# A change to a kernel

A Trainium2 kernel in raw Bass. Each change is traced through the code before it is run; then its result is given, and at the end why.

## The inputs

From the reference program:

~~~python
kernel_name = 'mk_decoder_postln_d2_seqx_r4_9d2732'
~~~

The reference program's inputs, by name, type and shape:

~~~text
x: float32 [4, 512, 256]
ctx_512: float32 [4, 1601, 128]
L0_attn_in_proj_weight: float32 [768, 256]
L0_attn_in_proj_bias: float32 [768]
L0_attn_out_proj_weight: float32 [256, 256]
L0_attn_out_proj_bias: float32 [256]
L0_xattn_Wq: float32 [256, 256]
L0_xattn_bq: float32 [256]
L0_xattn_Wk: float32 [128, 256]
L0_xattn_bk: float32 [256]
L0_xattn_Wv: float32 [128, 256]
L0_xattn_bv: float32 [256]
L0_ffn_w_router: float32 [16, 256]
L0_ffn_gate_up_proj: float32 [16, 256, 1024]
L0_ffn_down_proj: float32 [16, 512, 256]
L0_ffn_w_gate: float32 [512, 256]
L0_ffn_w_up: float32 [512, 256]
L0_ffn_w_down: float32 [256, 512]
L1_attn_wq_w: float32 [256, 256]
L1_attn_wq_b: float32 [256]
L1_attn_wk_w: float32 [256, 256]
L1_attn_wk_b: float32 [256]
L1_attn_wv_w: float32 [256, 256]
L1_attn_wv_b: float32 [256]
L1_attn_wo_w: float32 [256, 256]
L1_attn_wo_b: float32 [256]
L1_xattn_Wq: float32 [256, 256]
L1_xattn_bq: float32 [256]
L1_xattn_Wk: float32 [128, 256]
L1_xattn_bk: float32 [256]
L1_xattn_Wv: float32 [128, 256]
L1_xattn_bv: float32 [256]
L1_xattn_Wo: float32 [256, 256]
L1_xattn_bo: float32 [256]
L1_ffn_Wq: float32 [256, 256]
L1_ffn_routers: float32 [255, 256]
L1_ffn_leaf_keys: float32 [256, 256]
L1_ffn_leaf_values: float32 [256, 256]
L1_ffn_Wout_w: float32 [256, 256]
L1_ffn_Wout_b: float32 [256]
~~~

## The kernel

This version passes the check below. Parts that the changes do not touch are left out, as marked.

~~~python
from contextlib import ExitStack
import numpy as np
import concourse.bass as bass
from concourse import mybir
F32 = mybir.dt.float32
BF16 = mybir.dt.bfloat16
I32 = mybir.dt.int32
ALU = mybir.AluOpType
ACT = mybir.ActivationFunctionType
AX = mybir.AxisListType.X
P = 128
B, L, D = 4, 512, 256
N = B * L
T = N // P
TB = L // P
KD = D // P
H, HD = 16, 16
CTX, CD = 1601, 128
CT = -(-CTX // P)
E, F = 16, 512
FC = F // P
BANK = 512
EPS = 1e-5
SCALE = HD ** -0.5
G = 4
GROUPS = B * H // G
VW = 32
K_PARTS = (0, 1, 2, 0, 1, 0)
Q_PARTS = (0, 0, 0, 1, 1, 2)
QK_ROWS = HD * len(K_PARTS)
# ... lines 31 to 37 left out
class Tail:
    def __init__(self, env, c, name, banks, tiles, kc, behind=0, inputs=True):
        self.env, self.tiles, self.kc, self.banks, self.behind = env, tiles, kc, banks, behind
        self.tc = tc = len(tiles(0))
        self.ring = ring = TB // tc
        self.shared = banks[0] == banks[2]
        sb, sem = env.alloc(c)
# ... lines 45 to 62 left out
    def ps(self, which, c):
        width = 2 * BANK // self.ring
# ... lines 65 to 105 left out
    def dve_sum(self, dve, c, biased=True):
# ... lines 107 to 110 left out
        dve.tensor_tensor(self.r[:, c % self.ring, :, :], self.ps(1, c).rearrange("p (t n) -> p t n", t=self.tc),
                          self.x_chunk(c), ALU.add).then_inc(self.s_r, 1)
    def dve_stats(self, dve, c, ready=None):
# ... lines 114 to 122 left out
        dve.tensor_scalar(self.ve[:, u, :], self.mv[:, u, :, 1], EPS, None, ALU.add).then_inc(self.s_ve, 1)
# ... lines 124 to 143 left out
    def act_out(self, act, c):
# ... lines 145 to 147 left out
        width = self.tc * P
        for k in range(KD):
            last = act.activation(xT[:, k], self.ps(2, c)[:, k * width:(k + 1) * width].rearrange("p (t n) -> p t n", n=P),
                                  ACT.Copy)
        last.then_inc(self.s_xT, 1)
def slot_runs(slots):
    runs = []
    for i, j in enumerate(slots):
# ... lines 156 to 161 left out
    return runs
class Split:
    def __init__(self, env, c, name, width, bias, dst, slots, ring, rope=None, width_of=None):
        self.env, self.width, self.bias, self.dst, self.rope, self.ring = env, width, bias, dst, rope, ring
# ... lines 166 to 177 stand in the diff
        self.s_hi = sem(name + "_hi")
        self.s_rest = sem(name + "_rest")
        self.s_mid = sem(name + "_mid")
        self.s_lo = sem(name + "_lo")
        self.s_out = [sem(f"{name}_out{u}") for u in range(ring)]
    def freed(self, pe, n):
        pe.wait_ge(self.s_rot if self.rope else self.s_rest, n + 1)
    def act_hi(self, act, n, ps):
        u = n % self.ring
        if n >= self.ring:
            act.wait_ge(self.s_out[u], 16 * self.per * (n // self.ring))
        if self.rope:
            act.wait_ge(self.s_whole, n + 1)
            act.activation(self.parts[:, u, 0, 0:self.width_of(n)], self.whole[:, u, :], ACT.Copy).then_inc(self.s_hi, 1)
        else:
            act.wait_ge(self.s_full, n + 1)
            act.activation(self.parts[:, u, 0, 0:self.width_of(n)], ps, ACT.Identity, bias=self.bias(n)).then_inc(self.s_hi, 1)
    def act_mid(self, act, n):
# ... lines 196 to 206 stand in the diff
        u = n % self.ring
        dve.wait_ge(self.s_hi, n + 1)
        if n >= self.ring:
            dve.wait_ge(self.s_lo, n - self.ring + 1)
        if self.rope:
            dve.tensor_tensor(self.rest[:, u, 0:self.width_of(n)], self.whole[:, u, :], self.parts[:, u, 0, 0:self.width_of(n)],
                              ALU.subtract).then_inc(self.s_rest, 1)
        else:
            dve.scalar_tensor_tensor(self.rest[:, u, 0:self.width_of(n)], ps, self.bias(n), self.parts[:, u, 0, 0:self.width_of(n)],
                                     ALU.add, ALU.subtract).then_inc(self.s_rest, 1)
    def pool_whole(self, pool, n):
        u = n % self.ring
# ... lines 219 to 225 stand in the diff
        pool.tensor_tensor(self.parts[:, u, 2, 0:self.width_of(n)], self.rest[:, u, 0:self.width_of(n)], self.parts[:, u, 1, 0:self.width_of(n)],
                           ALU.subtract).then_inc(self.s_lo, 1)
    def sp_out(self, sp, n):
        sp.wait_ge(self.s_lo, n + 1)
        dst = self.dst(n)
        for s0, slots, j, same in slot_runs(self.slots(n)):
            src = self.parts[:, n % self.ring, j:j + (1 if same else slots), 0:self.width_of(n)]
            if same:
                src = src.to_broadcast([P, slots, self.width_of(n)])
            sp.dma_start(dst[:, s0:s0 + slots, :], src).then_inc(self.s_out[n % self.ring], 16)
    def sp_end(self, sp, blocks):
        for u in range(self.ring):
            sp.wait_ge(self.s_out[u], 16 * self.per * ((blocks - u + self.ring - 1) // self.ring))
class Values:
    def __init__(self, env, c, name, items, bias, dst):
        self.env, self.items, self.bias, self.dst = env, items, bias, dst
        sb, sem = env.alloc(c)
        self.v = sb(name + "_v", [P, 2, 4, H * VW], F32)
        self.s_zero = sem(name + "_zero")
        self.s_ones = sem(name + "_ones")
        self.s_full = sem(name + "_vfull")
        self.s_read = sem(name + "_vread")
        self.s_v = sem(name + "_v")
        self.s_out = [sem(f"{name}_vout{u}") for u in range(2)]
        self.sent = [0, 0]
        self.sent_before = []
        for n, (b, kts, rows) in enumerate(items):
            self.sent_before.append(self.sent[n % 2])
            self.sent[n % 2] += 16 * len(kts)
    def pool_init(self, pool):
# ... lines 256 to 258 left out
        pool.memset(v.rearrange("p (h w) -> p h w", w=VW)[:, :, HD:HD + 1], 1.0).then_inc(self.s_ones, 1)
    def dve_copy(self, dve, n, ps):
        b, kts, rows = self.items[n]
# ... lines 262 to 265 left out
        if n >= 2:
            dve.wait_ge(self.s_out[n % 2], self.sent_before[n])
        out = self.v[0:rows, n % 2, 0:k, :].rearrange("p k (h w) -> p (k h) w", w=VW)[:, :, 0:HD]
        src = ps[0:rows, 0:k * D].rearrange("p (k n) -> p k n", k=k)
# ... lines 270 to 272 left out
        last.then_inc(self.s_v, 1)
    def act_copy(self, act, n, ps):
        b, kts, rows = self.items[n]
# ... lines 276 to 279 left out
        if n >= 2:
            act.wait_ge(self.s_out[n % 2], self.sent_before[n])
        out = self.v[0:rows, n % 2, 0:k, :].rearrange("p k (h w) -> p (k h) w", w=VW)[:, :, 0:HD]
        act.activation(out, ps[0:rows, 0:k * D].rearrange("p (h d) -> p h d", d=HD), ACT.Copy).then_inc(self.s_read, 1)
    def pool_bias(self, pool, n):
        b, kts, rows = self.items[n]
# ... lines 286 to 289 left out
        last.then_inc(self.s_v, 1)
    def sp_out(self, sp, n):
        b, kts, rows = self.items[n]
        sp.wait_ge(self.s_v, n + 1)
        for i, kt in enumerate(kts):
            sp.dma_start(self.dst[b * G:(b + 1) * G, kt * P:kt * P + rows, :].rearrange("g p n -> p g n"),
                         self.v[0:rows, n % 2, i, :].rearrange("p (g n) -> p g n", g=G)).then_inc(self.s_out[n % 2], 16)
    def sp_end(self, sp):
        for u in range(2):
            sp.wait_ge(self.s_out[u], self.sent[u])
def l0_attn(nc, env):
# ... lines 301 to 310 left out
    with ExitStack() as c_:
        sb, sem = env.alloc(c_)
# ... lines 313 to 316 left out
        val = Values(env, c_, "xv", vitems, w["x_bv"], env.vx)
# ... lines 318 to 349 left out
        with nc.Block() as block:
            @block.sync
            def _(sp):
                sp.dma_start(env.cf[:, 0:CF_FIRST], env.d["cf"][:, 0:CF_FIRST]).then_inc(s_const, 16)
                for c in range(TB):
                    for k in range(KD):
                        sp.dma_start(env.xT[:, k, :].rearrange("p (s c n) -> p s c n", s=B, c=TB)[:, :, c, :],
                                     env.d["xT"].rearrange("(k p) (s c n) -> k c p s n", p=P, s=B, c=TB)[k][c]
                                     ).then_inc(s_xT[c], 16)
                for b in range(B):
                    sp.dma_start(env.ctxT[:, b * CTX:(b + 1) * CTX], env.d["ctxT"][:, b * CTX:(b + 1) * CTX]).then_inc(s_c[b], 16)
                    if b == 0:
                        sp.dma_start(env.x[:, :, :], env.d["x"].rearrange("(t p) n -> p t n", p=P)).then_inc(s_x, 16)
                sp.dma_start(env.cf[:, CF_FIRST:CF], env.d["cf"][:, CF_FIRST:CF]).then_inc(s_wc, 16)
                for p in range(PAIRS):
                    keys.sp_out(sp, p)
                    val.sp_out(sp, p)
                keys.sp_end(sp, PAIRS)
                val.sp_end(sp)
                sp.wait_ge(s_wc, 16 * (len(env.loads["c"]) + 1))
                sp.wait_ge(s_zd, 16 * -(-ETILES // ZR))
            @block.tensor
            def _(pe):
# ... lines 373 to 393 left out
                def pair(p):
# ... lines 395 to 405 left out
                    vb, kts, rows = vitems[p]
                    pe.wait_ge(s_c[vb], 16)
                    if p >= 1:
                        pe.wait_ge(val.s_read, p)
# ... lines 410 to 413 left out
                    last.then_inc(val.s_full, 1)
# ... lines 415 to 418 left out
                pe.wait_ge(s_wa, 16 * (len(env.loads["a"]) - 2))
# ... lines 420 to 440 left out
            def _(act):
                for n, (dst, src) in enumerate(env.loads["a"]):
                    act.dma_start(dst, src).then_inc(s_wa if n >= 2 else s_w0, 16)
                for dst, src in env.loads["c"]:
                    act.dma_start(dst, src).then_inc(s_wc, 16)
# ... lines 446 to 454 left out
                def pair(p):
                    if p == 0:
                        act.wait_ge(s_wa, 16 * (len(env.loads["a"]) - 2))
# ... lines 458 to 485 left out
            def _(pool):
# ... lines 487 to 494 left out
                pool.wait_ge(s_wa, 16 * (len(env.loads["a"]) - 2))
# ... lines 496 to 508 left out
            def _(dve):
# ... lines 510 to 568 left out
                dve.scalar_tensor_tensor(bparts[:, :], brow[:, 1, :], env.ident[0:3, 2:3], brow[:, 0, :],
                                         ALU.mult, ALU.add).then_inc(s_bp, 1)
# ... lines 571 to 573 left out
def l0_xattn(nc, env):
# ... lines 575 to 579 left out
    env.logits = M_PS[:, P:P + T * E]
    NQ = B * KD
    with ExitStack() as c_:
        sb, sem = env.alloc(c_)
# ... lines 584 to 602 left out
        s_q = sem("c0_q")
# ... lines 604 to 628 left out
        with nc.Block() as block:
            @block.sync
            def _(sp):
                full = (CT - 1) * P
                for b in range(B):
                    sp.dma_start(ctx_sb[:, b, 0:CT - 1, :],
                                 env.d["ctx"][b, 0:full, :].rearrange("(k p) n -> p k n", p=P)).then_inc(s_c[b], 16)
                    sp.dma_start(ctx_sb[0:ctx_rows(CT - 1), b, CT - 1, :], env.d["ctx"][b, full:CTX, :]).then_inc(s_c[b], 16)
            @block.tensor
            def _(pe):
                def half(n):
                    b, m = divmod(n, KD)
                    if n >= 4:
                        pe.wait_ge(s_q, n - 3)
# ... lines 643 to 646 left out
                def fold(b):
                    pe.wait_ge(s_q, KD * (b + 1))
# ... lines 649 to 654 left out
                def scores(t):
                    b = t // TB
                    pe.wait_ge(s_pr, t) if t >= 1 else pe.wait_ge(s_q, NQ)
# ... lines 658 to 664 left out
                def turn(t, n):
# ... lines 666 to 674 left out
                    for kt in range(k0, k1):
                        rows = ctx_rows(kt)
# ... lines 677 to 679 left out
                def values(t):
# ... lines 681 to 687 left out
                    for n, (k0, k1) in enumerate(ROUNDS):
                        pe.wait_ge(s_pTa, 2 * t + n + 1)
                        for kt in range(k0, k1):
                            rows = ctx_rows(kt)
# ... lines 692 to 737 left out
            def _(act):
                for n in range(NQ):
                    b, m = divmod(n, KD)
                    act.wait_ge(s_qps, n + 1)
                    act.activation(qT[:, m, b * L:(b + 1) * L], bank(n % 4), ACT.Identity,
                                   bias=w["c0_bq"][:, m:m + 1]).then_inc(s_q, 1)
                def turned(t, n):
# ... lines 745 to 750 left out
                    if n == 1:
                        rows = ctx_rows(CT - 1)
# ... lines 753 to 771 left out
            def _(pool):
                for t in range(T):
                    last = pool.tensor_tensor(env.x[:, t, :], env.x[:, t, :], w["c0_bv"], ALU.add)
                last.then_inc(s_xb, 1)
                for t in range(T):
                    pool.wait_ge(s_ve, t + 1)
                    pool.tensor_tensor(rstd[:, :], ve[:, :], env.mhalf[:, 0:1], ALU.pow).then_inc(s_rstd, 1)
            @block.vector
            def _(dve):
# ... lines 781 to 791 left out
                def shift(t):
                    dve.wait_ge(s_sps, t + 1)
                    dve.tensor_reduce(mxs[:, t:t + 1], S_PS[:, 0:CTX], AX, ALU.max).then_inc(s_mx, 1)
# ... lines 795 to 797 left out
                def norm(t):
# ... lines 799 to 803 left out
                    dve.scalar_tensor_tensor(r[:, t % 2, :], O_PS[:, 0:D], rinv[:, t:t + 1], env.x[:, t, :],
                                             ALU.mult, ALU.add).then_inc(s_r, 1)
# ... lines 806 to 808 left out
                    dve.tensor_scalar(ve[:, :], mv[:, 1:2], EPS, None, ALU.add).then_inc(s_ve, 1)
# ... lines 810 to 812 left out
                for b in range(B):
                    dve.wait_ge(s_fps, b + 1)
                    dve.tensor_copy(qk[:, b * L:(b + 1) * L], bank(4 + b % 2)).then_inc(s_f, 1)
# ... lines 816 to 818 left out
                for t in range(T + 2):
                    if 1 <= t <= T:
                        turned(t - 1)
                    if t < T:
# ... lines 823 to 829 stand in the diff
        sb, sem = env.alloc(c_)
        iota, thr, iota32 = env.iota16, env.thr16, env.iota32
        tiles = lambda c: list(range(c * TB, (c + 1) * TB))
        hT = sb("hT", [P, FC, N], F32)
        slot = sb("slot", [P, T], I32)
        xs = sb("xs", [P, T, D], F32)
# ... lines 836 to 850 left out
        silu = sb("silu", [P, 2, L], F32)
        items = [(c, f) for c in range(B) for f in range(FC)]
        ROUTE_ITEMS = 9
        def shared_pe(pe, n):
            c, f = items[n]
            if n == 0:
                pe.wait_ge(s_fw, 16 * len(env.loads["f"]))
# ... lines 858 to 877 left out
        with ExitStack() as c2:
# ... lines 879 to 897 left out
            with nc.Block() as block:
                @block.sync
                def _(sp):
                    for dst, src in env.loads["1"]:
                        sp.dma_start(dst, src).then_inc(s_l1, 16)
                    sp.wait_ge(s_l1, 16 * len(env.loads["1"]))
                @block.tensor
                def _(pe):
                    for n in range(2):
                        shared_pe(pe, n)
                    pe.wait_ge(s_cnt, 1)
                    pe.matmul(PS[:, BANK:BANK + E], env.tri, pre[:, T, :], start=True, stop=True)
                    pe.matmul(PS[:, BANK + E:BANK + 2 * E], env.ones, pre[:, T, :], start=True,
                              stop=True).then_inc(s_rank, 1)
                    for n in range(2, ROUTE_ITEMS):
                        shared_pe(pe, n)
                @block.scalar
                def _(act):
                    for dst, src in env.loads["f"]:
                        act.dma_start(dst, src).then_inc(s_fw, 16)
                    act.wait_ge(s_top, 1)
                    act.activation(en[:, :], top[:, :], ACT.Exp, scale=-1.0).then_inc(s_ex, 1)
                    for n in range(ROUTE_ITEMS):
                        shared_act(act, n)
                @block.gpsimd
                def _(pool):
                    pool.wait_ge(s_slot, 1)
                    for t in range(T):
                        pool.wait_ge(s_xs, t + 1)
                        pool.indirect_dma_start(out=env.xg, out_offset=bass.IndirectOffsetOnAxis(ap=slot[:, t:t + 1], axis=0),
                                                in_=xs[:, t, :], in_offset=None).then_inc(s_scat, 16)
                    pool.wait_ge(s_scat, 16 * T)
                @block.vector
                def _(dve):
# ... lines 932 to 955 left out
                    for t in range(T):
                        dve.tensor_scalar(xs[:, t, :], env.x[:, t, :], sg[:, t:t + 1], None, ALU.mult).then_inc(s_xs, 1)
# ... lines 958 to 973 left out
                    dve.tensor_copy(slot[:, :], sf[:, :]).then_inc(s_slot, 1)
# ... lines 975 to 981 left out
        with ExitStack() as c2:
            sb2, sem2 = env.alloc(c2)
# ... lines 984 to 1006 left out
            with nc.Block() as block:
# ... lines 1008 to 1127 left out
                def _(pool):
                    def out(j, u):
                        pool.wait_ge(s_y, j + 2)
                        pool.dma_start(env.yg_t[j], yt[:, u, :]).then_inc(s_yo[u], 16)
                    with pool.Fori(0, ETILES // R) as i:
                        for u in range(R):
                            out(i * R + u, u)
                    for j in range(ETILES // R * R, ETILES):
# ... lines 1136 to 1151 stand in the diff
            b, name, m = blocks[n]
            return w["s_b" + name][:, m:m + 1], w["s_b" + name][:, 1 - m:2 - m]
        def dst(n):
            b, name, m = blocks[n]
            return (env.qs if name == "q" else env.ks).rearrange("(b p m s) l -> b m p s l", b=B, p=P, m=KD)[b][m]
        sp_ = Split(env, c_, "sqk", L, bias, dst, lambda n: Q_PARTS if blocks[n][1] == "q" else K_PARTS, 4,
                    rope=lambda n: (env.cos, env.sin_neg if blocks[n][2] == 0 else env.sin))
        val = Values(env, c_, "sv", [(b, tuple(range(TB)), P) for b in range(B)], w["s_bv"], env.vs)
        pair = lambda item: PS[:, (4 + 2 * (item % 2)) * BANK:(6 + 2 * (item % 2)) * BANK]
        item_of = lambda n: 3 * (n // 4) + n % 4 // KD
        def item_free(pe, item):
            b, what = divmod(item - 2, 3)
            if b >= 0:
                pe.wait_ge(val.s_v, b + 1) if what == 2 else sp_.freed(pe, 4 * b + KD * what + 1)
        with nc.Block() as block:
            @block.gpsimd
            def _(pool):
                def gather(c):
                    for t in PAIR_TILES(c):
                        pool.indirect_dma_start(out=xs[:, t, :], out_offset=None, in_=env.yg,
                                                in_offset=bass.IndirectOffsetOnAxis(ap=slot[:, t:t + 1], axis=0)
                                                ).then_inc(s_ga[c], 16)
                for c in range(AHEAD):
                    gather(c)
                for c in range(STEPS):
                    if c < CHUNKS:
                        tail.pool_rstd(pool, c)
                    if c + AHEAD < CHUNKS:
                        gather(c + AHEAD)
                    if c == LAG - 2:
                        val.pool_init(pool)
                    for n in blocks_at(c):
                        sp_.pool_whole(pool, n)
                    for n in blocks_at(c - 1):
                        sp_.pool_lo(pool, n)
            @block.tensor
            def _(pe):
                for c in range(STEPS):
# ... lines 1190 to 1194 left out
                    for n in blocks_at(c):
# ... lines 1196 to 1202 left out
                        last.then_inc(sp_.s_full, 1)
                        if n % 4 == 3:
# ... lines 1205 to 1210 left out
                            last.then_inc(val.s_full, 1)
            @block.scalar
            def _(act):
                for c in range(STEPS):
                    if 2 <= c < CHUNKS + 2:
                        tail.act_out(act, c - 2)
                    for n in blocks_at(c - 1):
                        sp_.act_mid(act, n)
                    for n in blocks_at(c):
                        sp_.act_hi(act, n, None)
            @block.vector
            def _(dve):
                for c in range(STEPS):
                    if c < CHUNKS:
# ... lines 1225 to 1228 left out
                        dve.tensor_tensor(tail.r[:, u, :, :], tail.r[:, u, :, :], xs[:, 2 * c:2 * c + 2, :],
                                          ALU.add).then_inc(s_all, 1)
# ... lines 1231 to 1233 left out
                    if len(blocks_at(c - 1)) and blocks_at(c - 1)[-1] % 4 == 3:
                        b = blocks_at(c - 1)[-1] // 4
                        val.dve_copy(dve, b, pair(3 * b + 2))
                    for n in blocks_at(c):
                        m = blocks[n][2]
                        ps = pair(item_of(n))
                        sp_.dve_rot(dve, n, n - m + KD, ps[:, m * L:(m + 1) * L], ps[:, (1 - m) * L:(2 - m) * L])
                    for n in blocks_at(c - 1):
# ... lines 1242 to 1257 stand in the diff
    CUTS = -(-NK // BANK)
    KU = -(-NK // CUTS)
    units = [(h, qt, e) for h in range(G) for qt in range(TB) for e in range(CUTS)]
    keys_of = lambda qt, e: (0, (qt + 1) * P) if causal else (e * KU, min((e + 1) * KU, NK))
    R1 = 4
    U = len(units)
    EARLY = U // 2 + 2 * causal
    M_STEP = (U - EARLY) * STEPS // U + 3
    S1 = STEPS + 1
    def pos(g, n):
# ... lines 1268 to 1282 stand in the diff
        mx = sb(name + "_mx", [P, COLS], F32)
# ... lines 1284 to 1291 stand in the diff
        s_1free = sem(name + "_1free")
        s_step = sem(name + "_step")
        s_mh = sem(name + "_mh")
# ... lines 1295 to 1299 left out
        ring2 = lambda n: PS[:, (4 + n % R) * BANK:(5 + n % R) * BANK]
        O_PS = PS[:, 7 * BANK:8 * BANK]
        ONE = QK_ROWS
# ... lines 1303 to 1320 stand in the diff
                        sp.dma_start(Qst[ONE + e:ONE + e + 1, u, :, :].rearrange("p h (t n) -> p (h t) n", n=P),
# ... lines 1322 to 1334 stand in the diff
                        maxima(g * S1 + (1 + M_POS), (u + 1) % R)
                        reload(g, u)
                for g in range(ROUNDS * R, GROUPS - 1):
                    maxima(g * S1 + (1 + M_POS), (g + 1) % R)
                    if g + R < GROUPS:
                        reload(g, g % R)
            @block.gpsimd
            def _(pool):
                for u in range(R):
                    pool.memset(Kst[ONE:ONE + 2, u, :, :].rearrange("p h n -> p (h n)"), 1.0).then_inc(s_ones, 1)
            @block.tensor
            def _(pe):
                def unit(g, u, n, first):
                    if n == 0:
                        pe.wait_ge(s_k[u], 16 * KLOADS * (first + 1))
                        pe.wait_ge(s_q[u], 16 * (first + 1))
                    if n >= R1 or type(g) is not int or g:
# ... lines 1352 to 1355 left out
                    last = pe.matmul(o, Qst[0:QK_ROWS, u, h, qt * P:(qt + 1) * P], Kst[0:QK_ROWS, u, h, k0:k1],
# ... lines 1357 to 1381 left out
                def values(g, u, kt, first):
                    r = rows(kt)
                    if kt == 0:
                        pe.wait_ge(s_v[u], 16 * VLOADS * (first + 1))
                        pe.wait_ge(s_ot, g + 1)
                    pe.wait_ge(s_exp, g * S1 + (2 + pos(g, kt * G + G - 1)))
# ... lines 1388 to 1429 left out
            def _(act):
# ... lines 1431 to 1433 left out
                def output(g):
                    act.wait_ge(s_pv, g * KT + (R + KT))
                    act.activation(OT[:, bass.ds(g, 1), :].rearrange("p g n -> p (g n)"), O_PS, ACT.Copy).then_inc(s_ot, 1)
# ... lines 1437 to 1457 left out
                for g in range(ROUNDS * R + 1, GROUPS):
                    group(g, g % R, True, GROUPS - 1 - g)
                output(GROUPS - 1)
            @block.vector
            def _(dve):
                def maxima(g):
                    for n in range(U):
                        dve.wait_ge(s_1, g * U + (n + 1))
                        h, qt, e = units[n]
                        k0, k1 = keys_of(qt, e)
                        dve.tensor_reduce(part[:, h * TB + qt, e:e + 1], ring1(n)[:, 0:k1 - k0], AX, ALU.max).then_inc(s_1free, 1)
                    dve.wait_ge(s_1free, g * U + U)
                    dve.tensor_reduce(mx[:, :], part[:, :, :], AX, ALU.max).then_inc(s_step, 1)
                    dve.wait_ge(s_step, g * 2 + 1)
                    dve.tensor_scalar(mh[:, 0, :], mx[:, :], -1.0, None, ALU.mult).then_inc(s_step, 1)
                    dve.wait_ge(s_step, g * 2 + 2)
                    dve.scalar_tensor_tensor(mh[:, 1, :], mx[:, :], -1.0, mh[:, 0, :], ALU.mult, ALU.subtract).then_inc(s_mh, 1)
# ... lines 1475 to 1482 stand in the diff
        sb, sem = env.alloc(c_)
        tail = Tail(env, c_, name, (2, 4, 2), PAIR_TILES, KD, behind=3)
# ... lines 1485 to 1490 stand in the diff
        s_ops = sem(name + "_ops")
        s_rc = sem(name + "_rc")
        s_cx = sem(name + "_cx")
        with nc.Block() as block:
            @block.tensor
            def _(pe):
                def by_query(t):
# ... lines 1498 to 1500 left out
                    for g in range(G):
                        last = pe.transpose(PS[:, (t % 2) * BANK + g * P:(t % 2) * BANK + (g + 1) * P],
                                            OT[:, b * G + g, i * P:(i + 1) * P], env.ident)
                    last.then_inc(s_ops, 1)
                def query_block(n):
                    b, m = divmod(n, KD)
                    pe.wait_ge(tail.s_xT, TB // 2 * (b + 1))
                    if n >= 2:
                        sp_.freed(pe, n - 2)
                    for k in range(KD):
                        last = pe.matmul(Q_PS(n), w["x_wq"][:, k, m * P:(m + 1) * P], env.xT[:, k, b * L:(b + 1) * L],
                                         start=(k == 0), stop=(k == KD - 1))
                    last.then_inc(sp_.s_full, 1)
# ... lines 1514 to 1527 left out
            def _(act):
                for c in range(STEPS):
                    for n in blocks_at(c):
                        sp_.act_hi(act, n, Q_PS(n))
                    if 3 <= c < CHUNKS + 3:
                        tail.act_out(act, c - 3)
                    if c < CHUNKS:
                        tail.act_in(act, c)
                    for n in blocks_at(c):
                        sp_.act_mid(act, n)
            @block.gpsimd
            def _(pool):
                for c in range(STEPS):
                    if c < CHUNKS:
                        tail.pool_residual(pool, c, lambda t: bo)
                    if 1 <= c <= CHUNKS:
                        tail.pool_rstd(pool, c - 1)
                    for n in blocks_at(c):
                        sp_.pool_lo(pool, n)
            @block.vector
            def _(dve):
                def context(t):
# ... lines 1550 to 1553 left out
                    dve.reciprocal(rc[:, t % 2, :], o[:, :, HD:HD + 1].rearrange("p h n -> p (h n)")).then_inc(s_rc, 1)
                    dve.wait_ge(s_rc, t + 1)
                    dve.tensor_tensor(cx[:, t % 4, :].rearrange("p (h d) -> p h d", d=HD), o[:, :, 0:HD],
                                      rc[:, t % 2, :].unsqueeze(2).to_broadcast([P, H, HD]), ALU.mult).then_inc(s_cx, 1)
                for c in range(STEPS):
# ... lines 1559 to 1564 left out
                        tail.dve_sum(dve, c - 1)
                        tail.dve_stats(dve, c - 1)
                    for n in blocks_at(c):
                        sp_.dve_rest(dve, n, Q_PS(n))
# ... lines 1569 to 1577 stand in the diff
    NG = M - 1
    DEPTH = 8
    TC = 2
    with ExitStack() as c_:
        sb, sem = env.alloc(c_)
# ... lines 1583 to 1594 left out
        s_out = sem("d_out")
        with nc.Block() as block:
            @block.tensor
            def _(pe):
                for n, (a, b_, width) in enumerate((("d_wq", "d_rT", NG), ("d_lvT", "d_woT", D))):
# ... lines 1600 to 1645 left out
            def _(pool):
                for c in range(CHUNKS):
                    tail.pool_residual(pool, c, lambda t: w["d_bout"])
                for c in range(CHUNKS):
                    tail.pool_rstd(pool, c)
            @block.vector
            def _(dve):
# ... lines 1653 to 1657 left out
                def leaves(b):
# ... lines 1659 to 1662 left out
                    for level in range(1, DEPTH):
                        n = 1 << level
                        dst = leaf[:, b % 2, :, :] if level == DEPTH - 1 else lp[:, level % 2, :, 0:2 * n]
# ... lines 1666 to 1681 left out
            def _(sp):
                for c in range(CHUNKS):
                    sp.wait_ge(tail.s_xn, c + 1)
                    sp.dma_start(env.d["out"][c * TC * P:(c + 1) * TC * P, :].rearrange("(t p) n -> p t n", p=P),
                                 env.x[:, c * TC:(c + 1) * TC, :]).then_inc(s_out, 16)
                sp.wait_ge(s_out, 16 * CHUNKS)
CF = 5 * P + 2 * E + ETILES + 3 * L
CF_FIRST = 5 * P + 2 * E + ETILES
MATS = {
    "a0_in": (D, 3 * D, "a"), "a0_out": (D, D, "a"), "x_wk": (CD, D, "a"), "x_wv": (CD, D, "a"),
    "c0_wq": (D, D, "c"), "c0_wkT": (D, CD, "c"), "c0_wv": (CD, D, "c"), "f_router": (D, E, "c"),
# ... lines 1693 to 1701 stand in the diff
    env.d = d
    with ExitStack() as ctx:
        layer_sems = []
        def alloc(c):
            def sb(name, shape, dt):
                return c.enter_context(nc.sbuf_tensor(name, shape, dt))
            def sem(name, keep=False):
                handle = nc.alloc_semaphore(name)
                if not keep:
# ... lines 1711 to 1717 stand in the diff
        env.qx = scratch("qx", (B * H * QK_ROWS, L), BF16)
        env.vx = scratch("vx", (GROUPS, CTX, G * VW), F32)
        env.ks = scratch("ks", (B * H * QK_ROWS, L), BF16)
        env.qs = scratch("qs", (B * H * QK_ROWS, L), BF16)
        env.vs = scratch("vs", (GROUPS, L, G * VW), F32)
        env.xg = scratch("xg", (ETILES * P, D), F32)
        env.yg = scratch("yg", (ETILES * P, D), F32)
        env.xg_t = env.xg.rearrange("(j p) n -> j p n", p=P)
        env.yg_t = env.yg.rearrange("(j p) n -> j p n", p=P)
        env.gu_t, env.dn_t = d["f_gu"], d["f_dn"]
        psum = ctx.enter_context(nc.psum_tensor("psum", [P, 8 * BANK], F32))
        env.PS = psum[:, :]
        env.x = sb("x_sb", [P, T, D], F32)
        env.xT = sb("xT_sb", [P, KD, N], F32)
        env.cf = sb("cf_sb", [P, CF], F32)
        env.cb = sb("cb_sb", [P, 3 * P], BF16)
        mh = sb("mhalf", [P, TB], F32)
        env.mhalf = mh[:, :]
        at = 0
        parts = []
        for n in (P, P, P, P, P, E, E, ETILES, L, L, L):
            parts.append(env.cf[:, at:at + n])
# ... lines 1740 to 1746 stand in the diff
                if l == layer:
                    if k == P:
                        t = sbw(name + "_sb", [P, n], F32)
                        env.w[name] = t[:, :]
                        env.loads[layer].append((t[:, :], d[name]))
                    else:
                        t = sbw(name + "_sb", [P, k // P, n], F32)
                        env.w[name] = t
                        env.loads[layer].append((t[:, :, :], d[name].rearrange("(k p) n -> p k n", p=P)))
            if layer == "a":
                t = sbw("a0_bin_sb", [3, 3 * D], F32)
                env.w["a0_bin"] = t[:, :]
                env.loads[layer].insert(1, (t[:, :], d["a0_bin"].partition_broadcast(3)))
            for name, l in ROWS.items():
                if l == layer:
                    t = sbw(name + "_sb", [P, D], F32)
                    env.w[name] = t[:, :]
                    env.loads[layer].append((t[:, :], d[name].partition_broadcast(P)))
            for name, l in COLS.items():
                if l == layer:
                    t = sbw(name + "_sb", [P, KD], F32)
                    env.w[name] = t[:, :]
                    env.loads[layer].append((t[:, :], d[name]))
        with ExitStack() as c0:
            sbc, _ = alloc(c0)
            ctxT_sb = sbc("ctxT_sb", [CD, B * CTX], F32)
            env.ctxT = ctxT_sb
            weights("c", c0)
            with ExitStack() as c1:
                weights("a", c1)
# ... lines 1777 to 1801 stand in the diff
    f = np.zeros((P, CF), np.float32)
    i = np.arange(P)
    at = 0
# ... lines 1805 to 1808 left out
    put(np.eye(P, dtype=np.float32))
# ... lines 1810 to 1817 left out
    frac = (2 * np.arange(HD // 2) / HD).astype(np.float32)
    scale = np.power(np.float32(2500), frac).astype(np.float32)
    angle = np.arange(L).astype(np.float32)[None, :] / scale[:, None]
# ... lines 1821 to 1858 left out
~~~

## The check

Each version is built for the chip and then run in the instruction-level simulator with its race detector on. The run must end, and the outputs must be finite and agree with the reference within bounds. A version can fail by a data race, a semaphore race, a deadlock, NaN or inf, wrong values, a read of memory that it has not written, or a refusal by the build. The simulator fills memory that was never written with NaN and refuses most reads of bytes that still belong to an earlier tile. The race detector takes semaphore waits and drains, with what follows from them, as order. Queue order serves between TensorE's matmuls and transposes, except in the row-tile case below; on another engine it does not order a compute instruction's write after an earlier compute instruction's read, whatever the distance. It also counts as data races, when nothing orders them, two engines on one PSUM bank and 32-partition quadrant, reads included; two matmuls from different row tiles of one tiling mode into one bank and quadrant; and two Pool instructions in which different Q7 cores both read or both write the same 16 partitions, the cores being counted from each operand's start partition. A wait on an engine's compute instruction covers its earlier compute instructions. Most reads of SBUF or PSUM bytes last written under another tensor's name are refused, padding included.

## Change 1, to the kernel above

~~~diff
--- before.py
+++ after.py
@@ -166,12 +166,12 @@
         self.width_of = width_of or (lambda n: width)
         self.slots, self.per = slots, len(slot_runs(slots(0)))
         sb, sem = env.alloc(c)
-        self.parts = sb(name + "_parts", [P, ring, 3, width], BF16)
         self.rest = sb(name + "_rest", [P, ring, width], F32)
         if rope:
-            self.ta = sb(name + "_ta", [P, ring, width], F32)
-            self.tb = sb(name + "_tb", [P, ring, width], F32)
+            self.ta = sb(name + "_ta", [P, 2, width], F32)
+            self.tb = sb(name + "_tb", [P, 2, width], F32)
             self.whole = sb(name + "_whole", [P, ring, width], F32)
+        self.parts = sb(name + "_parts", [P, ring, 3, width], BF16)
         self.s_full = sem(name + "_full")
         self.s_rot = sem(name + "_rot")
         self.s_whole = sem(name + "_whole")
@@ -196,11 +196,11 @@
         act.wait_ge(self.s_rest, n + 1)
         act.activation(self.parts[:, n % self.ring, 1, 0:self.width_of(n)], self.rest[:, n % self.ring, 0:self.width_of(n)], ACT.Copy).then_inc(self.s_mid, 1)
     def dve_rot(self, dve, n, full, ps_a, ps_b):
-        u = n % self.ring
+        u = n % 2
         ba, bb = self.bias(n)
         dve.wait_ge(self.s_full, full)
-        if n >= self.ring:
-            dve.wait_ge(self.s_whole, n - self.ring + 1)
+        if n >= 2:
+            dve.wait_ge(self.s_whole, n - 1)
         dve.scalar_tensor_tensor(self.ta[:, u, :], ps_a, ba, self.rope(n)[0], ALU.add, ALU.mult)
         dve.scalar_tensor_tensor(self.tb[:, u, :], ps_b, bb, self.rope(n)[1], ALU.add, ALU.mult).then_inc(self.s_rot, 1)
     def dve_rest(self, dve, n, ps=None):
@@ -219,7 +219,7 @@
         pool.wait_ge(self.s_rot, n + 1)
         if n >= self.ring:
             pool.wait_ge(self.s_rest, n - self.ring + 1)
-        pool.tensor_tensor(self.whole[:, u, :], self.ta[:, u, :], self.tb[:, u, :], ALU.add).then_inc(self.s_whole, 1)
+        pool.tensor_tensor(self.whole[:, u, :], self.ta[:, n % 2, :], self.tb[:, n % 2, :], ALU.add).then_inc(self.s_whole, 1)
     def pool_lo(self, pool, n):
         u = n % self.ring
         pool.wait_ge(self.s_mid, n + 1)
@@ -823,7 +823,7 @@
                         shift(t)
                     if t >= 2:
                         norm(t - 2)
-def l0_ffn(nc, env):
+def l0_ffn(nc, env, hb):
     w, PS = env.w, env.PS
     R = 3
     with ExitStack() as c_:
@@ -1136,16 +1136,19 @@
                         out(j, j % R)
                     for u in range(R):
                         pool.wait_ge(s_yo[u], 16 * ((ETILES - u + R - 1) // R))
-        combine_and_prepare(nc, env, hT, xs, slot)
-def combine_and_prepare(nc, env, hT, xs, slot):
+        env.next_layer()
+        return combine_and_prepare(nc, env, hT, xs, slot, hb)
+def combine_and_prepare(nc, env, hT, xs, slot, hb):
     w, PS = env.w, env.PS
     LAG, AHEAD = 4, 3
+    FIRST_LOAD = 12
     blocks = [(b, name, m) for b in range(B) for name in ("q", "k") for m in range(KD)]
     STEPS = LAG + len(blocks) // KD + 1
     blocks_at = lambda c: range((c - LAG) * KD, (c - LAG + 1) * KD) if 0 <= (c - LAG) * KD < len(blocks) else ()
     with ExitStack() as c_:
         _, sem = env.alloc(c_)
         tail = Tail(env, c_, "t2", (0, 0, 2), PAIR_TILES, FC, inputs=False)
+        hb.semaphores(sem, "sa")
         s_all = sem("f_all")
         s_ga = [sem(f"f_ga{c}", keep=True) for c in range(CHUNKS)]
         def bias(n):
@@ -1242,16 +1245,47 @@
                         sp_.dve_rest(dve, n)
             @block.sync
             def _(sp):
+                def load(g):
+                    hb.load_q(sp, g, g)
+                    hb.load_k(sp, g, g)
                 for n in range(len(blocks)):
-                    sp_.sp_out(sp, n)
+                    if n == FIRST_LOAD:
+                        sp_.sp_end(sp, 4)
+                        sp.wait_ge(val.s_out[0], val.sent_before[2])
+                    if FIRST_LOAD <= n < FIRST_LOAD + hb.RING:
+                        load(n - FIRST_LOAD)
                     if n % 4 == 3:
                         val.sp_out(sp, n // 4)
-                sp_.sp_end(sp, len(blocks))
-                val.sp_end(sp)
-def heads_loop(nc, env, name, NK, causal, qp, kp, vp, OT):
+                    sp_.sp_out(sp, n)
+    def stored(sp):
+        sp_.sp_end(sp, len(blocks))
+        val.sp_end(sp)
+    return stored
+class HeadBuffers:
+    RING = 3
+    def __init__(self, env, c, name, NK, causal, qp, kp, vp, Q=None):
+        self.NK, self.causal, self.qp, self.kp, self.vp = NK, causal, qp, kp, vp
+        self.KLOADS = 1 if causal else len(K_PARTS)
+        sb, _ = env.alloc(c)
+        R = self.RING
+        self.K = sb(name + "_K", [P, R, G, NK], BF16)
+        self.Q = Q if Q is not None else sb(name + "_Q", [P, R, G, L], BF16)
+    def semaphores(self, sem, name):
+        self.s_k = [sem(f"{name}_k{u}") for u in range(self.RING)]
+        self.s_q = [sem(f"{name}_q{u}") for u in range(self.RING)]
+    def load_q(self, sp, g, u):
+        sp.dma_start(self.Q[0:QK_ROWS, u, :, :], self.qp(g)).then_inc(self.s_q[u], 16)
+    def load_k(self, sp, g, u):
+        if self.causal:
+            sp.dma_start(self.K[0:QK_ROWS, u, :, :], self.kp(g)).then_inc(self.s_k[u], 16)
+        else:
+            for j, part in enumerate(K_PARTS):
+                sp.dma_start(self.K[j:QK_ROWS:len(K_PARTS), u, :, :], self.kp(g, part)).then_inc(self.s_k[u], 16)
+def heads_loop(nc, env, name, hb, OT, stored=None):
     PS = env.PS
+    NK, causal, R = hb.NK, hb.causal, hb.RING
+    Kst, Qst, s_k, s_q, KLOADS = hb.K, hb.Q, hb.s_k, hb.s_q, hb.KLOADS
     KT = -(-NK // P)
-    R = 3
     STEPS = KT * G
     rows = lambda kt: min(P, NK - kt * P)
     q0 = lambda kt: kt * P if causal else 0
@@ -1268,15 +1302,12 @@
         return n + (n > M_STEP and not (type(g) is int and g == GROUPS - 1))
     M_POS = M_STEP + 1
     COLS = G * TB
-    KLOADS = 1 if causal else len(K_PARTS)
+    VLOADS = 1 if NK % P == 0 else 2
     LEAD = 8
-    VLOADS = 1 if NK % P == 0 else 2
     ROUNDS = (GROUPS - R - 1) // R
     assert U % R1 == 0 and GROUPS == R * ROUNDS + R + 1
     with ExitStack() as c:
         sb, sem = env.alloc(c)
-        Kst = sb(name + "_K", [P, R, G, NK], BF16)
-        Qst = sb(name + "_Q", [P, R, G, L], BF16)
         Vg = sb(name + "_V", [P, R, KT, G * VW], F32)
         Pr = sb(name + "_P", [P, R, G, L], F32)
         part = sb(name + "_part", [P, COLS, CUTS], F32)
@@ -1284,8 +1315,6 @@
         mh = sb(name + "_mh", [P, 2, COLS], BF16)
         mrow = sb(name + "_mrow", [2 * COLS, P], BF16)
         s_ones = sem(name + "_ones")
-        s_k = [sem(f"{name}_k{u}") for u in range(R)]
-        s_q = [sem(f"{name}_q{u}") for u in range(R)]
         s_v = [sem(f"{name}_v{u}") for u in range(R)]
         s_mq = [sem(f"{name}_mq{u}") for u in range(R)]
         s_1 = sem(name + "_1")
@@ -1303,18 +1332,12 @@
         with nc.Block() as block:
             @block.sync
             def _(sp):
-                def load_kq(g, u):
-                    sp.dma_start(Qst[0:QK_ROWS, u, :, :], qp(g)).then_inc(s_q[u], 16)
-                    if causal:
-                        sp.dma_start(Kst[0:QK_ROWS, u, :, :], kp(g)).then_inc(s_k[u], 16)
-                    else:
-                        for j, part in enumerate(K_PARTS):
-                            sp.dma_start(Kst[j:QK_ROWS:len(K_PARTS), u, :, :], kp(g, part)).then_inc(s_k[u], 16)
                 def load_v(g, u):
                     full = NK // P
-                    sp.dma_start(Vg[:, u, 0:full, :], vp[g][0:full * P, :].rearrange("(k p) n -> p k n", p=P)).then_inc(s_v[u], 16)
+                    sp.dma_start(Vg[:, u, 0:full, :],
+                                 hb.vp[g][0:full * P, :].rearrange("(k p) n -> p k n", p=P)).then_inc(s_v[u], 16)
                     if full < KT:
-                        sp.dma_start(Vg[0:rows(full), u, full, :], vp[g][full * P:NK, :]).then_inc(s_v[u], 16)
+                        sp.dma_start(Vg[0:rows(full), u, full, :], hb.vp[g][full * P:NK, :]).then_inc(s_v[u], 16)
                 def maxima(items_before, u):
                     sp.wait_ge(s_exp, items_before + 1)
                     for e in range(2):
@@ -1322,13 +1345,15 @@
                                      mrow[e * COLS:(e + 1) * COLS, :]).then_inc(s_mq[u], 16)
                 def reload(g, u):
                     sp.wait_ge(s_2, g * S1 + (1 + S1))
-                    load_kq(g + R, u)
+                    hb.load_q(sp, g + R, u)
+                    hb.load_k(sp, g + R, u)
                     sp.wait_ge(s_pv, g * KT + (R + KT))
                     load_v(g + R, u)
                 for g in range(R):
-                    load_kq(g, g)
                     load_v(g, g)
                 maxima(0, 0)
+                if stored:
+                    stored(sp)
                 with sp.Fori(0, ROUNDS) as i:
                     for u in range(R):
                         g = i * R + u
@@ -1475,8 +1500,9 @@
                 maxima(0)
                 with dve.Fori(1, GROUPS) as g:
                     maxima(g)
-def heads_tail(nc, env, name, OT, wo, bo, queries=False):
+def heads_tail(nc, env, name, OT, wo, bo, hb=None):
     w, PS = env.w, env.PS
+    queries = hb is not None
     STEPS = CHUNKS + (4 if queries else 3)
     blocks_at = lambda c: range((c - 5) // 2 * KD, (c - 3) // 2 * KD) if queries and c >= 5 and c % 2 else ()
     with ExitStack() as c_:
@@ -1485,6 +1511,8 @@
         if queries:
             sp_ = Split(env, c_, "xq", L, lambda n: w["x_bq"][:, n % KD:n % KD + 1],
                         lambda n: env.qx.rearrange("(n p s) l -> n p s l", p=P, s=len(Q_PARTS))[n], lambda n: Q_PARTS, 4)
+            hb.semaphores(sem, "xa")
+            s_wd = sem("l1_wd")
         Q_PS = lambda n: PS[:, (6 + n % 2) * BANK:(7 + n % 2) * BANK]
         rc = sb(name + "_rc", [P, 2, H], F32)
         cx = sb(name + "_cx", [P, 4, D], F32)
@@ -1569,9 +1597,18 @@
             if queries:
                 @block.sync
                 def _(sp):
+                    for g in range(hb.RING):
+                        hb.load_k(sp, g, g)
+                    for dst, src in env.loads["d"]:
+                        sp.dma_start(dst, src).then_inc(s_wd, 16)
                     for n in range(B * KD):
+                        if n == 2 * KD:
+                            sp_.sp_end(sp, KD)
+                            for g in range(hb.RING):
+                                hb.load_q(sp, g, g)
                         sp_.sp_out(sp, n)
                     sp_.sp_end(sp, B * KD)
+                    sp.wait_ge(s_wd, 16 * len(env.loads["d"]))
 def l1_tree(nc, env):
     w, PS = env.w, env.PS
     M = D
@@ -1693,9 +1730,9 @@
     "f_wg": (D, F, "f"), "f_wu": (D, F, "f"), "f_wd": (F, D, "f"),
     "s_wq": (D, D, "1"), "s_wk": (D, D, "1"), "s_wv": (D, D, "1"), "s_wo": (D, D, "1"),
     "x_wq": (D, D, "1"), "x_wo": (D, D, "1"),
-    "d_wq": (D, D, "1"), "d_rT": (D, D - 1, "1"), "d_lvT": (D, D, "1"), "d_woT": (D, D, "1"),
+    "d_wq": (D, D, "d"), "d_rT": (D, D - 1, "d"), "d_lvT": (D, D, "d"), "d_woT": (D, D, "d"),
 }
-ROWS = {"a0_bout": "a", "x_bv": "a", "c0_bv": "c", "s_bv": "1", "s_bo": "1", "x_bo": "1", "d_bout": "1"}
+ROWS = {"a0_bout": "a", "x_bv": "a", "c0_bv": "c", "s_bv": "1", "s_bo": "1", "x_bo": "1", "d_bout": "d"}
 COLS = {"x_bk": "a", "c0_bq": "c", "c0_bk": "c", "s_bq": "1", "s_bk": "1", "x_bq": "1"}
 def build(nc, d):
     env = Env()
@@ -1711,7 +1748,16 @@
                     layer_sems.append(handle)
                 return handle
             return sb, sem
-        env.alloc = alloc
+        def next_layer():
+            with nc.Block() as block:
+                @block.sync
+                def _(sp):
+                    for handle in layer_sems:
+                        sp.sem_clear(handle)
+            for handle in layer_sems:
+                nc.release_semaphore(handle)
+            layer_sems.clear()
+        env.alloc, env.next_layer = alloc, next_layer
         sb, sem = alloc(ctx)
         scratch = lambda name, shape, dt: nc.dram_tensor(name, shape, dt, kind="Internal").ap()
         env.kx = scratch("kx", (B * D, 3, CTX), BF16)
@@ -1740,7 +1786,7 @@
             at += n
         env.ident, _, _, env.tri, env.ones, env.iota16, env.thr16, env.iota32, env.cos, env.sin, env.sin_neg = parts
         env.identb, env.mask_q, env.mask_k = (env.cb[:, i * P:(i + 1) * P] for i in range(3))
-        env.w, env.loads = {}, {"a": [], "c": [], "f": [], "1": []}
+        env.w, env.loads = {}, {"a": [], "c": [], "f": [], "1": [], "d": []}
         def weights(layer, c):
             sbw, _ = alloc(c)
             for name, (k, n, l) in MATS.items():
@@ -1777,25 +1823,21 @@
                 l0_attn(nc, env)
             l0_xattn(nc, env)
         weights("1", ctx)
+        stacks = lambda a: lambda g: a.rearrange("(g h r) n -> g r h n", g=GROUPS, r=QK_ROWS)[g]
+        kx_part = lambda g, j: env.kx.rearrange("(g h d) j n -> j g d h n", g=GROUPS, d=HD)[j][g]
+        sa = HeadBuffers(env, ctx, "sa", L, True, stacks(env.qs), stacks(env.ks), env.vs)
         with ExitStack() as c0:
             weights("f", c0)
-            l0_ffn(nc, env)
-        with nc.Block() as block:
-            @block.sync
-            def _(sp):
-                for handle in layer_sems:
-                    sp.sem_clear(handle)
-        for handle in layer_sems:
-            nc.release_semaphore(handle)
-        layer_sems.clear()
-        stacks = lambda a: lambda g: a.rearrange("(g h r) n -> g r h n", g=GROUPS, r=QK_ROWS)[g]
-        kx_part = lambda g, j: env.kx.rearrange("(g h d) j n -> j g d h n", g=GROUPS, d=HD)[j][g]
+            stored = l0_ffn(nc, env, sa)
+        weights("d", ctx)
         with ExitStack() as c1:
-            sbc, _ = alloc(c1)
-            OT = sbc("OT", [P, GROUPS, L], F32)
-            heads_loop(nc, env, "sa", L, True, stacks(env.qs), stacks(env.ks), env.vs, OT)
-            heads_tail(nc, env, "t3", OT, env.w["s_wo"], env.w["s_bo"], queries=True)
-            heads_loop(nc, env, "xa", CTX, False, stacks(env.qx), kx_part, env.vx, OT)
+            sb1, _ = alloc(c1)
+            OT = sb1("OT", [P, GROUPS, L], F32)
+            heads_loop(nc, env, "sa", sa, OT, stored)
+            with ExitStack() as c2:
+                xa = HeadBuffers(env, c2, "xa", CTX, False, stacks(env.qx), kx_part, env.vx, Q=sa.Q)
+                heads_tail(nc, env, "t3", OT, env.w["s_wo"], env.w["s_bo"], xa)
+                heads_loop(nc, env, "xa", xa, OT)
             heads_tail(nc, env, "t4", OT, env.w["x_wo"], env.w["x_bo"])
         l1_tree(nc, env)
 def constants():
~~~

### Trace

1. Hunks, in order.
   - Split: `parts` is allocated last; `ta` and `tb` shrink from 4 slots to 2.
   - `dve_rot` and `pool_whole` index them by `n % 2`, with `wait_ge(self.s_whole, n - 1)`.
   - `l0_ffn` takes `hb`. `env.next_layer()` clears and releases semaphores before `combine_and_prepare`.
   - The combine SP stream issues the first Q and K loads of "sa" at n = 12..14, moves `val.sp_out` ahead of `sp_out(n)`, and returns `stored` in place of the final waits.
   - `HeadBuffers` holds K, Q, `s_k` and `s_q`. `heads_loop` takes it and calls `stored(sp)`.
   - The t3 tail loads K of "xa", the "d" weights and later Q.
   - Loads "d" are split from "1"; xa reuses `sa.Q`.

2. Can `ta` be overwritten early? `dve_rot(2)` waits s_whole >= 1, so block 0's Pool add is finished; n = 3 waits 2; n = 15 waits 14, so block 13 is done and that block owned slot 1. Pool reads slot `n % 2` after s_rot >= n + 1, and that increment sits on the later DVE write. `whole`, `rest` and `parts` stay at 4 slots with their old waits. Closed by the s_whole wait.

3. Does the tighter ring deadlock? At step c DVE rotates n and n+1 and needs Pool's wholes of step c-1. Those need s_rot from DVE step c-1 and s_rest of n-6 or older. Before them Pool ran `pool_lo` for the blocks of c-3, which needs rests done by DVE in step c-2. Every edge points back, so no cycle forms.

4. `next_layer` runs after the expert block, whose Pool stream waits every `s_yo[u]`. The t2 tail, Split, Values, sa and `s_ga` semaphores are created after it, so none is cleared while live. The clears sit in their own Block, as the old ones did. `s_ga` is `keep=True` and may now take a recycled id; it has been cleared to 0, which agrees with the Trainium skill's DMA rule that a DMA semaphore be 0 at first use. How the allocator treats a recycled id is not printed.

5. SP stream in combine. Values item b goes out at n = 4b+3, before block n. Its s_v comes from `dve_copy(b)`, which DVE runs before `dve_rest` of blocks 4b+2 and 4b+3. DVE's preceding step needs s_hi of 4b and 4b+1, hence stores of 4b-4 and 4b-3, issued long before. No cycle.

6. Are the early loads ordered after the stores? At n = 12 `sp_end(sp, 4)` waits 16·3·1 on each of four s_out: (4-0+3)//4 = 1 and (4-3+3)//4 = 1. Blocks 0..3 are batch 0's q and k, and groups 0..2 lie in batch 0. By n = 12 later stores share these semaphores: could block 4's increments make up block 0's 48? `act_hi(4)` waits s_out[0] >= 48 before filling the slot, and block 4's store follows through s_hi, s_rest, s_mid, s_lo. So block 0 is complete before block 4 can increment. Values is alike: item 2 goes out at n = 11, yet `dve_copy(2)` waits s_out[0] >= 64 first. The SP wait at `sent_before[2]` = 64 covers item 0, hence vs groups 0..3.

7. Stores can be in flight when `c_` closes. Are their source bytes overwritten before `stored`? Offsets above the end of sa.K/sa.Q, taking stack allocation: before, f weights 12288, hT 32768, slot 64, xs 16384, silu 4096, rest 8192, ta and tb 8192, whole 8192; `parts` therefore starts at 90176 or higher, and `val.v` above it. After: d weights 2048+2040+2048+2048+1024 = 9208, OT 32768, Vg 3·4·128·4 = 6144, Pr 24576, small tensors under 1 KiB: about 73.5 KB. The new sa tensors end below `parts`. Only t3 and the xa loop reach higher, and SP has passed `stored` by the end of the sa block. The move of `parts` serves this.

8. `load_v(0..2)` before `stored` reads vs groups 0..2, finished per step 6. Reloads of group 3 onward come after `stored`, which waits for all 16 blocks and all four Values items. qs and ks loads of groups 0..2 overlap later stores only in time, on disjoint DRAM rows.

9. t3: K loads go to xa.K, allocated in c2 after the sa block; kx was finished in l0_attn by `keys.sp_end`. They write rows 0..95; the Pool memset writes 96..97 later. PE waits 16·6·(first+1) = 96 for group 0, the six loads issued. At n = 4 `sp_end(sp, KD)` waits 48 on slots 0 and 1 and 0 on slots 2 and 3; block 4's store is not yet issued. Blocks 0 and 1 make up batch 0 of qx, covering groups 0..2. `load_q` writes sa.Q after the sa block's PE reads, under the same tensor name that xa reads.

10. d weights: removed from "1", allocated by `weights("d", ctx)`, loaded in t3, waited at 16·len, read only in `l1_tree`. `d_bout` moves likewise. The count waits of "1" use len and follow.

11. Space in the xa loop: x 16384, xT 16384, cf about 8956 (ETILES taken near 31), cb 768, mhalf 16, weights "1" 15384, sa 24576, d 9208, OT 32768, xa.K 3·4·1601·2 = 38424, Vg 3·13·128·4 = 19968, Pr 24576, part 256, mx 64, mh 64, mrow 256: about 208052 of about 212800 bytes. It fits, provided the left-out lines hold no large tensor.

12. Space in combine: 57892 + 24576 + 12288 + 32768 + 64 + 16384 + 4096 + 36864 + 16384 = 201316, plus the tail's `r` 4096 = 205412, plus small tensors on lines left out. About 7.5 KB remain; the growth over the passing version is 24576 - 9208 - 8192 = 7176. The unseen lines keep this total from being closed. The expert phase grows by 15368 and its tensors are not printed.

13. Semaphore count: the second layer gains t2, Split (11), Values (7) and a few others. Two head loops of 21 each with their `s_k` and `s_q`, the tails and the tree leave it below the 256 on the core, of which some are reserved, on the printed names.

14. Weighing: no ordering fault follows from the printed lines. The riskiest new access is the store reading `parts` and `val.v` after their release; the address layout of step 7 and `stored(sp)` close it. What remains is the build's space and the recycled ids. The forecast is a pass.

Verdict before the run: it passes the check (chance of passing: 79 in 100).

### Result

The version passed the check.

## Why change 1 passed

A near version failed with a data race:

~~~text
RaceCondition: Single-core race (core 0)
WRITE(sa_part) without proper synchronization with prior op READ(sqk_parts) that updates sqk_out0 to 192, but this WRITE only waited on sqk_out0 >= 144. The prior op is SDMA packets on HWDGE queue of SP (qSPDynamicHW) engines 0,1,2,3,4,5,6,7,8,9,10,11,12,13,14,15 (#248 on engine 0).
Prior Instruction I-4684 :  SP DMACopy out=[dt.bfloat16@qs_set+2361856:[[6144, 128], [1, 512]]] in=[dt.bfloat16@sqk_parts_set+1024:[[6144, 128], [1, 512]]] queue=qSPDynamicHW mode=Copy oob_is_err=True cce_op=AluOpType.bypass single_packet=False ant_dge_precooked=True  update:S[sqk_out0]+=16
[cut]
~~~

From that version to this one (the hunks that bear on the fault; 6 others are left out):

~~~diff
--- before.py
+++ after.py
@@ -167,5 +167,4 @@
         self.slots, self.per = slots, len(slot_runs(slots(0)))
         sb, sem = env.alloc(c)
-        self.parts = sb(name + "_parts", [P, ring, 3, width], BF16)
         self.rest = sb(name + "_rest", [P, ring, width], F32)
         if rope:
@@ -173,4 +172,5 @@
             self.tb = sb(name + "_tb", [P, 2, width], F32)
             self.whole = sb(name + "_whole", [P, ring, width], F32)
+        self.parts = sb(name + "_parts", [P, ring, 3, width], BF16)
         self.s_full = sem(name + "_full")
         self.s_rot = sem(name + "_rot")
~~~

The riskiest point is that `combine_and_prepare` ends while stores from `parts` and `val.v` may still be in flight. Their final waits, in `stored(sp)`, order SP only. DVE writes `sa_part` in the sa block without waiting on them.

What protects this is placement. With `self.parts` allocated after `rest`, `ta`, `tb` and `whole`, the printed tensors alone put it at least 90176 bytes above the end of the sa buffers. The sa loop's tensors, with the "d" weights and `OT`, end at about 73150. This takes stack allocation; the run agrees with it.

The near version allocated `parts` first, 24576 bytes lower. Its span covered `sa_part`, at about 72700. The message names the pair: `WRITE(sa_part)` against `READ(sqk_parts)`, with `sqk_out0` at 192 needed and only 144 waited. Four blocks use slot 0, at 48 each, so 192 is block 12's store. The 144 equals what `act_hi(12)` waits for. Of Split's tensors, the sa block's bytes now reach `rest` at most; only compute engines touch it, and they finish within the combine block.

The deciding rule comes from the message and the check: a compute engine's write to a reused byte must be ordered after the DMA that reads it, by semaphore waits and drains or what follows from them. The Trainium skill also says a DMA's data is settled only at its full count. In the t3 tail no final wait is deferred: `sp_.sp_end(sp, B * KD)` waits inside that block.

The trace in hindsight. The forecast was right. Step 7 decided it: it asked what the unfinished stores read and laid both sets of tensors out in bytes. Its sums recount correctly: 90176 for the lowest start of `parts`, and 73144 for the sizes up to the sa end, which it gave as about 73.5 KB. Step 6's 48 and 64 hold too. Step 3 has one slip: it names `s_rest` of n-6 or older, but Pool's whole of block n-1 waits for the rest of block n-5. That rest is done in DVE step c-2, so its conclusion of no cycle stands. Steps 4, 12 and 13 rested on unprinted allocator behaviour or left-out tensors and semaphores, and step 11 on a guessed ETILES. The pass settles that the build has room and that the recycled ids are accepted. It does not settle anything about the chip.

To carry over. When the final wait on outgoing DMAs is moved past the release of their source buffers, lay out in bytes every tensor written before that wait and check that none falls on the source; a wait on the issuing engine alone does not protect against another engine's write.
